# A change to a kernel

A Trainium2 kernel in raw Bass. Each change is traced through the code before it is run; then its result is given, and at the end why.

## The inputs

From the reference program:

~~~python
kernel_name = 'mk_cond_seq_d1_seqx_r2_a484a7'
~~~

The reference program's inputs, by name, type and shape:

~~~text
x: float32 [16, 512, 512]
itok_B_0_2: int32 [16]
L0_cond_w1_nr: float32 [512, 512]
L0_cond_b1_nr: float32 [512]
L0_cond_w2_nr: float32 [512, 512]
L0_cond_b2_nr: float32 [512]
L0_cond_w1_tsr: float32 [512, 512]
L0_cond_b1_tsr: float32 [512]
L0_cond_w2_tsr: float32 [512, 512]
L0_cond_b2_tsr: float32 [512]
L0_cond_w1_sr: float32 [512, 1024]
L0_cond_b1_sr: float32 [1024]
L0_cond_w2_sr: float32 [1024, 512]
L0_cond_b2_sr: float32 [512]
L0_cond_w3_sr: float32 [512, 512]
L0_cond_b3_sr: float32 [512]
L0_cond_gamma: float32 [512]
L0_cond_beta: float32 [512]
~~~

## The kernel

This version passes the check below.

~~~python
from contextlib import ExitStack
import concourse.bass as bass
from concourse import mybir
P = 128
NBATCH = 16
T = 512
H = 512
HC = H // P
TT = T // P
EPS = 1e-5
NR, TSR, SR, NONE = 0, 1, 2, 3
W1, W2, W3 = {NR: 0, SR: 8, TSR: 28}, {NR: 4, SR: 16, TSR: 32}, {SR: 24}
N_WCHUNK = 36
B1, B2 = {NR: 0, TSR: 4, SR: 8}, {SR: 16}
N_BCOL = 20
R_GAMMA, R_BETA, N_ROW = 3, 4, 5
ITEMS = [("x", 0), ("w", 0), ("x", 1)] + [("w", u) for u in range(1, N_WCHUNK // 2)]
SLOTS = [0, 1, 2, 3, 4, 0, 1, 2, 3, 4] + [0, 1, 2] * 3 + [0]
N_ITEM = len(ITEMS)
Y_ITEMS = 10
NEEDS = {NR: ITEMS.index(("w", 3)) + 1, SR: ITEMS.index(("w", 13)) + 1, TSR: N_ITEM, NONE: N_ITEM}
WOVEN = {NR: (1, 2, 2, 3, 3), SR: (0, 1, 1, 1), TSR: (), NONE: ()}
def item_before(i):
    before = [n for n in range(i) if SLOTS[n] == SLOTS[i]]
    return before[-1] if before else None
def conditional_mlp(nc, x, x_t, cond, weights, bias_cols, rows, out):
    fp32, fp32r, i32 = mybir.dt.float32, mybir.dt.float32r, mybir.dt.int32
    ALU, ACT = mybir.AluOpType, mybir.ActivationFunctionType
    ctx = ExitStack()
    with ctx:
        def sb(name, shape, dt=fp32):
            return ctx.enter_context(nc.sbuf_tensor(name, shape, dt))
        def sem(name):
            return ctx.enter_context(nc.semaphore(name))
        w_hi = sb("w_hi", [P, N_WCHUNK, H], fp32r)
        w_lo = sb("w_lo", [P, N_WCHUNK, H], fp32r)
        stage = sb("stage", [P, 3, 2, T])
        x_hi = sb("x_hi", [P, HC, T], fp32r)
        x_lo = sb("x_lo", [P, HC, T], fp32r)
        g_hi = sb("g_hi", [P, 4, T], fp32r)
        g_lo = sb("g_lo", [P, 4, T], fp32r)
        y = sb("y", [P, TT, H])
        row = sb("row", [P, N_ROW, H])
        bcol = sb("bcol", [P, N_BCOL])
        cond_sb = sb("cond_sb", [1, NBATCH], i32)
        bn = sb("bn", [P, TT, 6])
        mv = sb("mv", [P, TT, 2])
        var_eps = sb("var_eps", [P, TT])
        rstd = sb("rstd", [P, TT])
        power = sb("power", [P, TT])
        bank = [ctx.enter_context(nc.psum_tensor(f"bank{i}", [P, 512], fp32)) for i in range(8)]
        g_hi32 = g_hi[:, :, :].bitcast(fp32)
        x_hi32 = x_hi[:, :, :].bitcast(fp32)
        w_hi32 = w_hi[:, :, :].bitcast(fp32)
        s_const = sem("s_const")
        s_power = sem("s_power")
        s_full = [sem(f"s_full{i}") for i in range(5)]
        s_hi = sem("s_hi")
        s_item = sem("s_item")
        s_xs = sem("s_xs")
        s_stage = sem("s_stage")
        s_h = sem("s_h")
        s_g = sem("s_g")
        s_gs = sem("s_gs")
        s_y = sem("s_y")
        s_acc = sem("s_acc")
        s_row = [sem(f"s_row{t}") for t in range(TT)]
        s_xb = sem("s_xb")
        s_ev = sem("s_ev")
        s_bn = sem("s_bn")
        s_mv = sem("s_mv")
        s_var = sem("s_var")
        s_eps = sem("s_eps")
        s_rstd = sem("s_rstd")
        s_rstd_end = sem("s_rstd_end")
        s_v = sem("s_v")
        s_v_end = sem("s_v_end")
        s_n = sem("s_n")
        s_fin = sem("s_fin")
        s_out = [sem(f"s_out{t}") for t in range(TT)]
        def take(eng, s, n=1):
            eng.wait_ge(s, n)
            eng.sem_inc(s, -n)
        def dispatch(eng, b, body):
            c = eng.value_load(cond_sb[0:1, bass.ds(b, 1)])
            with eng.If(c == NR):
                body(NR)
            with eng.Else():
                with eng.If(c == SR):
                    body(SR)
                with eng.Else():
                    with eng.If(c == TSR):
                        body(TSR)
                    with eng.Else():
                        body(NONE)
        def over_batches(eng, step):
            step(0, True, False)
            with eng.Fori(1, NBATCH - 1) as b:
                step(b, False, False)
            step(NBATCH - 1, False, True)
        def slot(s):
            return stage[:, s, :, :] if s < 3 else y[:, 2 * (s - 3):2 * (s - 3) + 2, :]
        def n_hidden(kind):
            return {NR: 4, TSR: 4, SR: 8, NONE: 0}[kind]
        def hidden_bank(kind, j):
            if kind != SR:
                return j
            return (3, 2)[j] if j < 2 else 4 + (j - 2) % 4
        def first_items(kind, split):
            left = iter(range(NEEDS[NR], N_ITEM))
            for _ in range(NEEDS[kind] - NEEDS[NR]):
                split(next(left))
            def behind(j):
                for n in range(WOVEN[kind][j] if j < len(WOVEN[kind]) else 0):
                    split(next(left))
                if j == n_hidden(kind):
                    for i in left:
                        split(i)
            return behind
        block = ctx.enter_context(nc.Block())
        @block.sync
        def _(eng):
            x_rows = x.rearrange("b (p c) h -> b p c h", c=TT)
            out_rows = out.rearrange("b (p c) h -> b p c h", c=TT)
            x_halves = x_t.rearrange("b f p n -> (b f) p n")
            def load_slot(s, src):
                eng.dma_start(slot(s), src.rearrange("p (c n) -> p c n", c=2)).then_inc(s_full[s], 16)
            def tile_of(dram, b, t):
                return dram[bass.ds(b, 1), :, t, :].rearrange("a p h -> p (a h)")
            def store(b, t):
                take(eng, s_fin)
                eng.dma_start(tile_of(out_rows, b, t), y[:, t, :]).then_inc(s_out[t], 16)
            def load_row(b, t):
                eng.dma_start(y[:, t, :], tile_of(x_rows, b, t)).then_inc(s_row[t], 16)
            for i, (what, n) in enumerate(ITEMS):
                if item_before(i) is not None:
                    eng.wait_ge(s_item, item_before(i) + 1)
                load_slot(SLOTS[i], x_halves[n] if what == "x" else weights[n])
                if i == 4:
                    eng.dma_start(cond_sb[:, :], cond.rearrange("(a b) -> a b", a=1)).then_inc(s_const, 16)
                    eng.dma_start(bcol[:, :], bias_cols).then_inc(s_const, 16)
                    eng.dma_start(row[:, :, :], rows.rearrange("(a r) h -> a r h", a=1).to_broadcast([P, N_ROW, H])).then_inc(s_const, 16)
                if i == Y_ITEMS + 3:
                    eng.wait_ge(s_item, Y_ITEMS)
                    for t in range(TT):
                        load_row(0, t)
            for f in range(2):
                eng.wait_ge(s_item, max(n for n in range(N_ITEM) if SLOTS[n] == f) + 1)
                load_slot(f, x_halves[2 + f])
            def step(b, last=False):
                if not last:
                    for f in range(2):
                        take(eng, s_stage)
                        load_slot(f, x_halves[bass.ds(b * 2 + (2 + f), 1), :, :].rearrange("a p n -> p (a n)"))
                def reload(t):
                    take(eng, s_out[t], 16)
                    load_row(b, t)
                for t in range(TT):
                    store(b - 1, t)
                    if t >= 2:
                        reload(t - 2)
                reload(2)
                reload(3)
            with eng.Fori(1, NBATCH - 1) as b:
                step(b)
            step(NBATCH - 1, True)
            for t in range(TT):
                store(NBATCH - 1, t)
            for t in range(TT):
                take(eng, s_out[t], 16)
        @block.tensor
        def _(eng):
            def product(dst, a_hi, a_lo, b_hi, b_lo, first, final):
                eng.matmul(dst, a_hi, b_hi, start=first, stop=False)
                eng.matmul(dst, a_hi, b_lo, start=False, stop=False)
                return eng.matmul(dst, a_lo, b_hi, start=False, stop=final)
            def layer1(kind, j, staged=False):
                dst, n = bank[hidden_bank(kind, j)][:, :], bass.ts(j % HC, P)
                wide = 2 if kind == SR else 1
                for c in range(HC):
                    if staged and c % 2 == 0:
                        eng.wait_ge(s_item, 2 + c)
                    w = W1[kind] + wide * c + j // HC
                    last = product(dst, w_hi[:, w, n], w_lo[:, w, n], x_hi[:, c, :], x_lo[:, c, :], c == 0, c == HC - 1)
                last.then_inc(s_h, 1)
            def layer2_sr(j, i):
                w, n = W2[SR] + j, bass.ts(i, P)
                return product(bank[i][:, :], w_hi[:, w, n], w_lo[:, w, n], g_hi[:, j % 4, :], g_lo[:, j % 4, :], j == 0, j == 7)
            def last_layer(w, claim):
                def add(j, t):
                    n = bass.ts(t, P)
                    return product(bank[4 + t][:, :], g_hi[:, j, n], g_lo[:, j, n], w_hi[:, w + j, :], w_lo[:, w + j, :], j == 0, j == HC - 1)
                for j in range(2):
                    take(eng, s_gs)
                    for t in range(TT):
                        if claim and j == 0:
                            take(eng, s_acc)
                        add(j, t)
                take(eng, s_gs, 2)
                for t in range(TT):
                    add(2, t)
                    add(3, t).then_inc(s_y, 1)
            def step(b, first, last):
                def body(kind):
                    if not first:
                        for f in range(2):
                            take(eng, s_xs)
                            eng.sem_inc(s_stage, 1)
                    if kind == NONE:
                        return
                    if not (first and kind == NR):
                        eng.wait_ge(s_item, NEEDS[kind])
                    if kind != SR:
                        for j in range(HC):
                            layer1(kind, j, staged=first and kind == NR and j == 0)
                        if first and kind == NR:
                            eng.wait_ge(s_item, NEEDS[NR])
                        last_layer(W2[kind], claim=True)
                        return
                    for j in range(4):
                        if j == 2:
                            take(eng, s_acc, 4)
                        layer1(kind, j)
                    for j in range(6):
                        if j != 1:
                            take(eng, s_gs)
                        for i in range(HC):
                            if j == 0 and i == 2:
                                take(eng, s_gs)
                            layer2_sr(j, i)
                        if j + 4 < 8:
                            layer1(kind, j + 4)
                    take(eng, s_gs, 2)
                    for i in range(HC):
                        layer2_sr(6, i)
                        layer2_sr(7, i).then_inc(s_h, 1)
                    last_layer(W3[SR], claim=False)
                dispatch(eng, b, body)
            eng.wait_ge(s_const, 48)
            eng.sem_inc(s_acc, 4)
            over_batches(eng, step)
        @block.scalar
        def _(eng):
            def hi_slot(s, dst):
                take(eng, s_full[s], 16)
                eng.copy(dst, slot(s)).then_inc(s_hi, 1)
            def split_item(i):
                what, n = ITEMS[i]
                hi_slot(SLOTS[i], (x_hi if what == "x" else w_hi)[:, 2 * n:2 * n + 2, :])
            def gelu(psum, slot, col, landed=1):
                if landed:
                    take(eng, s_h, landed)
                b = bcol[:, col:col + 1]
                eng.activation(g_hi[:, slot, :], psum, ACT.Gelu, bias=b)
                eng.activation(psum, psum, ACT.Gelu, bias=b).then_inc(s_g, 1)
            def step(b, first, last):
                def body(kind):
                    behind = first_items(kind, split_item) if first else None
                    for j in range(n_hidden(kind)):
                        gelu(bank[hidden_bank(kind, j)][:, :], j % 4, B1[kind] + j)
                        if first:
                            behind(j)
                    if first:
                        behind(n_hidden(kind))
                    if not last:
                        for f in range(2):
                            hi_slot(f, x_hi[:, 2 * f:2 * f + 2, :])
                    if kind == SR:
                        for i in range(HC):
                            gelu(bank[i][:, :], i, B2[SR] + i, (1, 1, 2, 0)[i])
                    if last:
                        return
                    for t in range(TT):
                        take(eng, s_v)
                        take(eng, s_rstd)
                        eng.activation(y[:, t, :], y[:, t, :], ACT.Copy, scale=rstd[:, t:t + 1]).then_inc(s_n, 1)
                dispatch(eng, b, body)
            for i in range(NEEDS[NR]):
                split_item(i)
            eng.wait_ge(s_const, 48)
            over_batches(eng, step)
        @block.vector
        def _(eng):
            def lo_slot(s, lo, hi32, c):
                take(eng, s_hi)
                return eng.tensor_tensor(lo[:, c, :], slot(s), hi32[:, c, :], ALU.subtract)
            def split_item(i):
                what, n = ITEMS[i]
                lo, hi32 = (x_lo, x_hi32) if what == "x" else (w_lo, w_hi32)
                lo_slot(SLOTS[i], lo, hi32, slice(2 * n, 2 * n + 2)).then_inc(s_item, 1)
            def lo_chunk(psum, slot):
                take(eng, s_g)
                eng.tensor_tensor(g_lo[:, slot, :], psum, g_hi32[:, slot, :], ALU.subtract).then_inc(s_gs, 1)
            def residual(kind, t):
                take(eng, s_xb)
                if kind != NONE:
                    take(eng, s_y)
                    eng.tensor_tensor(y[:, t, :], bank[4 + t][:, :], y[:, t, :], ALU.add).then_inc(s_ev, 1)
            def stats(kind, t):
                if kind != NONE:
                    take(eng, s_ev)
                    eng.sem_inc(s_acc, 1)
                eng.bn_stats(bn[:, t, :], y[:, t, :]).then_inc(s_bn, 1)
            def moments(kind, t):
                take(eng, s_bn)
                eng.bn_aggr(mv[:, t, :], bn[:, t, :]).then_inc(s_mv, 1)
            def centre(kind, t, done):
                take(eng, s_mv)
                eng.sem_inc(s_var, 1)
                eng.scalar_tensor_tensor(out=y[:, t, :], in0=y[:, t, :], scalar=mv[:, t, 0:1], in1=row[:, R_GAMMA, :],
                                         op0=ALU.subtract, op1=ALU.mult).then_inc(done, 1)
            def finish(t):
                take(eng, s_v_end)
                take(eng, s_rstd_end)
                eng.scalar_tensor_tensor(out=y[:, t, :], in0=y[:, t, :], scalar=rstd[:, t:t + 1], in1=row[:, R_BETA, :],
                                         op0=ALU.mult, op1=ALU.add).then_inc(s_fin, 1)
            def step(b, first, last):
                def body(kind):
                    behind = first_items(kind, split_item) if first else None
                    for j in range(n_hidden(kind)):
                        lo_chunk(bank[hidden_bank(kind, j)][:, :], j % 4)
                        if first:
                            behind(j)
                    if first:
                        behind(n_hidden(kind))
                    if not last:
                        for f in range(2):
                            lo_slot(f, x_lo, x_hi32, slice(2 * f, 2 * f + 2)).then_inc(s_xs, 1)
                    if kind == SR:
                        for i in range(HC):
                            lo_chunk(bank[i][:, :], i)
                    if last:
                        for t in range(TT + 1):
                            if t < TT:
                                residual(kind, t)
                            if t > 0:
                                finish_later = t - 1
                                centre(kind, finish_later, s_v_end)
                            if t < TT:
                                stats(kind, t)
                                moments(kind, t)
                            if t > 0:
                                finish(t - 1)
                        return
                    for t in range(0, TT, 2):
                        residual(kind, t)
                        residual(kind, t + 1)
                        stats(kind, t)
                        stats(kind, t + 1)
                        moments(kind, t)
                        moments(kind, t + 1)
                        centre(kind, t, s_v)
                        centre(kind, t + 1, s_v)
                dispatch(eng, b, body)
            for i in range(NEEDS[NR]):
                split_item(i)
            eng.wait_ge(s_const, 48)
            over_batches(eng, step)
        @block.gpsimd
        def _(eng):
            eng.memset(power[:, :], -0.5).then_inc(s_power, 1)
            eng.wait_ge(s_power, 1)
            eng.wait_ge(s_const, 48)
            def step(b, first, last):
                def body(kind):
                    for t in range(TT):
                        take(eng, s_row[t], 16)
                        if kind == NONE:
                            eng.sem_inc(s_xb, 1)
                        else:
                            eng.tensor_tensor(y[:, t, :], y[:, t, :], row[:, kind, :], ALU.add).then_inc(s_xb, 1)
                dispatch(eng, b, body)
                n = 1 if last else 2
                for t in range(0, TT, n):
                    take(eng, s_var, n)
                    eng.tensor_scalar(var_eps[:, t:t + n], mv[:, t:t + n, 1], EPS, None, ALU.add).then_inc(s_eps, 1)
                    take(eng, s_eps)
                    eng.tensor_tensor(rstd[:, t:t + n], var_eps[:, t:t + n], power[:, t:t + n], ALU.pow).then_inc(
                        s_rstd_end if last else s_rstd, n)
                if not last:
                    for t in range(TT):
                        take(eng, s_n)
                        eng.tensor_tensor(y[:, t, :], y[:, t, :], row[:, R_BETA, :], ALU.add).then_inc(s_fin, 1)
            over_batches(eng, step)
def kernel(x, itok_B_0_2, L0_cond_w1_nr, L0_cond_b1_nr, L0_cond_w2_nr, L0_cond_b2_nr, L0_cond_w1_tsr, L0_cond_b1_tsr,
           L0_cond_w2_tsr, L0_cond_b2_tsr, L0_cond_w1_sr, L0_cond_b1_sr, L0_cond_w2_sr, L0_cond_b2_sr, L0_cond_w3_sr,
           L0_cond_b3_sr, L0_cond_gamma, L0_cond_beta):
    import numpy as np
    import concourse.bacc as bacc
    from concourse.bass_utils import run_bass_kernel_spmd
    x = np.ascontiguousarray(x)
    def by_column(w):
        h, n = w.shape
        return np.asarray(w).reshape(P, HC, n // H, H).transpose(1, 2, 0, 3).reshape(-1, P, H)
    def by_chunk(w):
        return np.asarray(w).reshape(-1, P, H)
    chunks = np.concatenate([
        by_column(L0_cond_w1_nr), by_chunk(L0_cond_w2_nr), by_column(L0_cond_w1_sr), by_chunk(L0_cond_w2_sr),
        by_chunk(L0_cond_w3_sr), by_column(L0_cond_w1_tsr), by_chunk(L0_cond_w2_tsr)])
    arrays = {
        "x": x,
        "x_t": np.ascontiguousarray(
            x.reshape(NBATCH, P, TT, P, HC).transpose(0, 4, 3, 2, 1).reshape(NBATCH, 2, 2, P, T).transpose(0, 1, 3, 2, 4)
        ).reshape(NBATCH, 2, P, 2 * T),
        "cond": np.ascontiguousarray(itok_B_0_2),
        "weights": np.ascontiguousarray(chunks.reshape(N_WCHUNK // 2, 2, P, H).transpose(0, 2, 1, 3)).reshape(-1, P, 2 * H),
        "bias_cols": np.ascontiguousarray(np.concatenate([
            np.asarray(L0_cond_b1_nr), np.asarray(L0_cond_b1_tsr), np.asarray(L0_cond_b1_sr), np.asarray(L0_cond_b2_sr)]).reshape(N_BCOL, P).T),
        "rows": np.stack([np.asarray(a) for a in (L0_cond_b2_nr, L0_cond_b2_tsr, L0_cond_b3_sr, L0_cond_gamma, L0_cond_beta)]),
    }
    nc = bacc.Bacc("TRN2", target_bir_lowering=False, num_devices=1)
    args = [nc.dram_tensor(n, a.shape, mybir.dt.from_np(a.dtype), kind="ExternalInput").ap() for n, a in arrays.items()]
    out = nc.dram_tensor("out", x.shape, mybir.dt.float32, kind="ExternalOutput").ap()
    conditional_mlp(nc, *args, out)
    result = run_bass_kernel_spmd(nc, [arrays], core_ids=[0])
    return result.results[0]["out"]
~~~

## The check

Each version is built for the chip and then run in the instruction-level simulator with its race detector on. The run must end, and the outputs must be finite and agree with the reference within bounds. A version can fail by a data race, a semaphore race, a deadlock, NaN or inf, wrong values, a read of memory that it has not written, or a refusal by the build. The simulator fills memory that was never written with NaN and refuses most reads of bytes that still belong to an earlier tile.

## Change 1, to the kernel above

~~~diff
--- before.py
+++ after.py
@@ -14,15 +14,22 @@
 B1, B2 = {NR: 0, TSR: 4, SR: 8}, {SR: 16}
 N_BCOL = 20
 R_GAMMA, R_BETA, N_ROW = 3, 4, 5
-ITEMS = [("x", 0), ("w", 0), ("x", 1)] + [("w", u) for u in range(1, N_WCHUNK // 2)]
-SLOTS = [0, 1, 2, 3, 4, 0, 1, 2, 3, 4] + [0, 1, 2] * 3 + [0]
-N_ITEM = len(ITEMS)
-Y_ITEMS = 10
-NEEDS = {NR: ITEMS.index(("w", 3)) + 1, SR: ITEMS.index(("w", 13)) + 1, TSR: N_ITEM, NONE: N_ITEM}
-WOVEN = {NR: (1, 2, 2, 3, 3), SR: (0, 1, 1, 1), TSR: (), NONE: ()}
-def item_before(i):
-    before = [n for n in range(i) if SLOTS[n] == SLOTS[i]]
-    return before[-1] if before else None
+PAIRS = {"nr": 0, "sr": 4, "tsr": 14}
+EARLY = [("x0", 0), ("nr", 0), ("x0", 1), ("nr", 1), ("nr", 2), ("nr", 3),
+         ("sr", 0), ("sr", 1), ("sr", 2), ("sr", 3)]
+EARLY_SLOTS = [0, 1, 2, 3, 4, 0, 1, 2, 3, 4]
+N_PROLOGUE = 6
+SR_REST = [("sr", n) for n in range(4, 10)]
+X1, TSR_ALL = [("x1", 0), ("x1", 1)], [("tsr", n) for n in range(4)]
+def late_loads(kind):
+    if kind == NR:
+        return list(zip(X1 + SR_REST + TSR_ALL, [0, 1] + [2, 0, 1, 2, 0, 1] + [2, 0, 1, 2]))
+    return list(zip(SR_REST + TSR_ALL + X1, [2, 0, 1, 2, 0, 1] + [2, 0, 1, 2] + [0, 1]))
+def late_splits(kind):
+    rest = EARLY[N_PROLOGUE:]
+    if kind == NR:
+        return rest[:1], [rest[1:3], rest[3:], [], []], SR_REST[4:]
+    return rest + SR_REST, [[]] * 8, []
 def conditional_mlp(nc, x, x_t, cond, weights, bias_cols, rows, out):
     fp32, fp32r, i32 = mybir.dt.float32, mybir.dt.float32r, mybir.dt.int32
     ALU, ACT = mybir.AluOpType, mybir.ActivationFunctionType
@@ -53,10 +60,14 @@
         x_hi32 = x_hi[:, :, :].bitcast(fp32)
         w_hi32 = w_hi[:, :, :].bitcast(fp32)
         s_const = sem("s_const")
+        s_cond = sem("s_cond")
+        s_bias = sem("s_bias")
+        s_affine = sem("s_affine")
         s_power = sem("s_power")
         s_full = [sem(f"s_full{i}") for i in range(5)]
+        s_tsr = [sem(f"s_tsr{i}") for i in range(4)]
         s_hi = sem("s_hi")
-        s_item = sem("s_item")
+        s_split = {g: sem(f"s_split_{g}") for g in ("x0", "x1", "nr", "sr", "tsr")}
         s_xs = sem("s_xs")
         s_stage = sem("s_stage")
         s_h = sem("s_h")
@@ -70,7 +81,7 @@
         s_bn = sem("s_bn")
         s_mv = sem("s_mv")
         s_var = sem("s_var")
-        s_eps = sem("s_eps")
+        s_own = sem("s_own")
         s_rstd = sem("s_rstd")
         s_rstd_end = sem("s_rstd_end")
         s_v = sem("s_v")
@@ -106,25 +117,25 @@
             if kind != SR:
                 return j
             return (3, 2)[j] if j < 2 else 4 + (j - 2) % 4
-        def first_items(kind, split):
-            left = iter(range(NEEDS[NR], N_ITEM))
-            for _ in range(NEEDS[kind] - NEEDS[NR]):
-                split(next(left))
-            def behind(j):
-                for n in range(WOVEN[kind][j] if j < len(WOVEN[kind]) else 0):
-                    split(next(left))
-                if j == n_hidden(kind):
-                    for i in left:
-                        split(i)
-            return behind
+        def operand(item):
+            group, n = item
+            if group in PAIRS:
+                n += PAIRS[group]
+            c = slice(2 * n, 2 * n + 2)
+            if group in PAIRS:
+                return w_hi[:, c, :], w_lo[:, c, :], w_hi32[:, c, :]
+            return x_hi[:, c, :], x_lo[:, c, :], x_hi32[:, c, :]
+        def slot_of(kind):
+            return {**dict(zip(EARLY, EARLY_SLOTS)), **dict(late_loads(kind))}
         block = ctx.enter_context(nc.Block())
         @block.sync
         def _(eng):
             x_rows = x.rearrange("b (p c) h -> b p c h", c=TT)
             out_rows = out.rearrange("b (p c) h -> b p c h", c=TT)
             x_halves = x_t.rearrange("b f p n -> (b f) p n")
-            def load_slot(s, src):
-                eng.dma_start(slot(s), src.rearrange("p (c n) -> p c n", c=2)).then_inc(s_full[s], 16)
+            eng.dma_start(cond_sb[:, :], cond.rearrange("(a b) -> a b", a=1)).then_inc(s_cond, 16)
+            def load_slot(s, src, full=None):
+                eng.dma_start(slot(s), src.rearrange("p (c n) -> p c n", c=2)).then_inc(full or s_full[s], 16)
             def tile_of(dram, b, t):
                 return dram[bass.ds(b, 1), :, t, :].rearrange("a p h -> p (a h)")
             def store(b, t):
@@ -132,21 +143,38 @@
                 eng.dma_start(tile_of(out_rows, b, t), y[:, t, :]).then_inc(s_out[t], 16)
             def load_row(b, t):
                 eng.dma_start(y[:, t, :], tile_of(x_rows, b, t)).then_inc(s_row[t], 16)
-            for i, (what, n) in enumerate(ITEMS):
-                if item_before(i) is not None:
-                    eng.wait_ge(s_item, item_before(i) + 1)
-                load_slot(SLOTS[i], x_halves[n] if what == "x" else weights[n])
-                if i == 4:
-                    eng.dma_start(cond_sb[:, :], cond.rearrange("(a b) -> a b", a=1)).then_inc(s_const, 16)
+            def load_item(item, s, former):
+                group, n = item
+                if former:
+                    eng.wait_ge(s_split[former[0]], former[1] + 1)
+                load_slot(s, weights[PAIRS[group] + n] if group in PAIRS else x_halves[n + (2 if group == "x1" else 0)],
+                          s_tsr[n] if group == "tsr" else None)
+            def load_broadcast(first, end, s):
+                eng.dma_start(row[:, first:end, :], rows.rearrange("(a r) h -> a r h", a=1)[:, first:end, :].to_broadcast(
+                    [P, end - first, H])).then_inc(s, 16)
+            in_slot = {}
+            for i, (item, s) in enumerate(zip(EARLY, EARLY_SLOTS)):
+                load_item(item, s, in_slot.get(s))
+                in_slot[s] = item
+                if i == 2:
                     eng.dma_start(bcol[:, :], bias_cols).then_inc(s_const, 16)
-                    eng.dma_start(row[:, :, :], rows.rearrange("(a r) h -> a r h", a=1).to_broadcast([P, N_ROW, H])).then_inc(s_const, 16)
-                if i == Y_ITEMS + 3:
-                    eng.wait_ge(s_item, Y_ITEMS)
-                    for t in range(TT):
-                        load_row(0, t)
-            for f in range(2):
-                eng.wait_ge(s_item, max(n for n in range(N_ITEM) if SLOTS[n] == f) + 1)
-                load_slot(f, x_halves[2 + f])
+            def body(kind):
+                held = dict(in_slot)
+                for i, (item, s) in enumerate(late_loads(kind)):
+                    if i == 2:
+                        load_broadcast(0, R_GAMMA, s_bias)
+                        for t in range(TT):
+                            if t % 2 == 0:
+                                y_item = in_slot[3 + t // 2]
+                                eng.wait_ge(s_split[y_item[0]], y_item[1] + 1)
+                            load_row(0, t)
+                    if i == 4:
+                        load_broadcast(R_GAMMA, N_ROW, s_affine)
+                    load_item(item, s, held[s])
+                    held[s] = item
+                for f in range(2):
+                    eng.wait_ge(s_split[held[f][0]], held[f][1] + 1)
+            dispatch(eng, 0, body)
             def step(b, last=False):
                 if not last:
                     for f in range(2):
@@ -179,7 +207,8 @@
                 wide = 2 if kind == SR else 1
                 for c in range(HC):
                     if staged and c % 2 == 0:
-                        eng.wait_ge(s_item, 2 + c)
+                        eng.wait_ge(s_split["x0"], c // 2 + 1)
+                        eng.wait_ge(s_split["nr"], c // 2 + 1)
                     w = W1[kind] + wide * c + j // HC
                     last = product(dst, w_hi[:, w, n], w_lo[:, w, n], x_hi[:, c, :], x_lo[:, c, :], c == 0, c == HC - 1)
                 last.then_inc(s_h, 1)
@@ -208,19 +237,24 @@
                             eng.sem_inc(s_stage, 1)
                     if kind == NONE:
                         return
-                    if not (first and kind == NR):
-                        eng.wait_ge(s_item, NEEDS[kind])
+                    if kind == SR:
+                        eng.wait_ge(s_split["sr"], 4)
+                    if kind == TSR:
+                        eng.wait_ge(s_split["tsr"], 4)
+                    if first and kind != NR:
+                        eng.wait_ge(s_split["x0"], 2)
                     if kind != SR:
                         for j in range(HC):
                             layer1(kind, j, staged=first and kind == NR and j == 0)
-                        if first and kind == NR:
-                            eng.wait_ge(s_item, NEEDS[NR])
+                        if kind == NR:
+                            eng.wait_ge(s_split["nr"], 4)
                         last_layer(W2[kind], claim=True)
                         return
                     for j in range(4):
                         if j == 2:
                             take(eng, s_acc, 4)
                         layer1(kind, j)
+                    eng.wait_ge(s_split["sr"], 8)
                     for j in range(6):
                         if j != 1:
                             take(eng, s_gs)
@@ -234,9 +268,10 @@
                     for i in range(HC):
                         layer2_sr(6, i)
                         layer2_sr(7, i).then_inc(s_h, 1)
+                    eng.wait_ge(s_split["sr"], 10)
                     last_layer(W3[SR], claim=False)
                 dispatch(eng, b, body)
-            eng.wait_ge(s_const, 48)
+            eng.wait_ge(s_cond, 16)
             eng.sem_inc(s_acc, 4)
             over_batches(eng, step)
         @block.scalar
@@ -244,9 +279,8 @@
             def hi_slot(s, dst):
                 take(eng, s_full[s], 16)
                 eng.copy(dst, slot(s)).then_inc(s_hi, 1)
-            def split_item(i):
-                what, n = ITEMS[i]
-                hi_slot(SLOTS[i], (x_hi if what == "x" else w_hi)[:, 2 * n:2 * n + 2, :])
+            def split_item(item, s):
+                hi_slot(s, operand(item)[0])
             def gelu(psum, slot, col, landed=1):
                 if landed:
                     take(eng, s_h, landed)
@@ -255,14 +289,20 @@
                 eng.activation(psum, psum, ACT.Gelu, bias=b).then_inc(s_g, 1)
             def step(b, first, last):
                 def body(kind):
-                    behind = first_items(kind, split_item) if first else None
+                    before, behind, final = late_splits(kind) if first else ([], [[]] * 8, [])
+                    slots = slot_of(kind)
+                    for item in before:
+                        split_item(item, slots[item])
                     for j in range(n_hidden(kind)):
                         gelu(bank[hidden_bank(kind, j)][:, :], j % 4, B1[kind] + j)
-                        if first:
-                            behind(j)
+                        for item in behind[j]:
+                            split_item(item, slots[item])
                     if first:
-                        behind(n_hidden(kind))
-                    if not last:
+                        for item in X1:
+                            split_item(item, slots[item])
+                        for item in SR_REST[:4] if kind == NR else []:
+                            split_item(item, slots[item])
+                    elif not last:
                         for f in range(2):
                             hi_slot(f, x_hi[:, 2 * f:2 * f + 2, :])
                     if kind == SR:
@@ -274,20 +314,22 @@
                         take(eng, s_v)
                         take(eng, s_rstd)
                         eng.activation(y[:, t, :], y[:, t, :], ACT.Copy, scale=rstd[:, t:t + 1]).then_inc(s_n, 1)
+                    for item in final:
+                        split_item(item, slots[item])
                 dispatch(eng, b, body)
-            for i in range(NEEDS[NR]):
-                split_item(i)
-            eng.wait_ge(s_const, 48)
+            for item, s in zip(EARLY[:N_PROLOGUE], EARLY_SLOTS):
+                split_item(item, s)
+            eng.wait_ge(s_const, 16)
+            eng.wait_ge(s_cond, 16)
             over_batches(eng, step)
         @block.vector
         def _(eng):
-            def lo_slot(s, lo, hi32, c):
+            def lo_slot(s, lo, hi32):
                 take(eng, s_hi)
-                return eng.tensor_tensor(lo[:, c, :], slot(s), hi32[:, c, :], ALU.subtract)
-            def split_item(i):
-                what, n = ITEMS[i]
-                lo, hi32 = (x_lo, x_hi32) if what == "x" else (w_lo, w_hi32)
-                lo_slot(SLOTS[i], lo, hi32, slice(2 * n, 2 * n + 2)).then_inc(s_item, 1)
+                return eng.tensor_tensor(lo, slot(s), hi32, ALU.subtract)
+            def split_item(item, s):
+                _, lo, hi32 = operand(item)
+                lo_slot(s, lo, hi32).then_inc(s_split[item[0]], 1)
             def lo_chunk(psum, slot):
                 take(eng, s_g)
                 eng.tensor_tensor(g_lo[:, slot, :], psum, g_hi32[:, slot, :], ALU.subtract).then_inc(s_gs, 1)
@@ -316,16 +358,26 @@
                                          op0=ALU.mult, op1=ALU.add).then_inc(s_fin, 1)
             def step(b, first, last):
                 def body(kind):
-                    behind = first_items(kind, split_item) if first else None
+                    before, behind, final = late_splits(kind) if first else ([], [[]] * 8, [])
+                    slots = slot_of(kind)
+                    for item in before:
+                        split_item(item, slots[item])
                     for j in range(n_hidden(kind)):
                         lo_chunk(bank[hidden_bank(kind, j)][:, :], j % 4)
-                        if first:
-                            behind(j)
+                        for item in behind[j]:
+                            split_item(item, slots[item])
                     if first:
-                        behind(n_hidden(kind))
-                    if not last:
+                        for item in X1:
+                            split_item(item, slots[item])
+                        eng.wait_ge(s_split["x1"], 2)
+                        eng.sem_inc(s_xs, 2)
+                        for item in SR_REST[:4] if kind == NR else []:
+                            split_item(item, slots[item])
+                        eng.wait_ge(s_affine, 16)
+                    elif not last:
                         for f in range(2):
-                            lo_slot(f, x_lo, x_hi32, slice(2 * f, 2 * f + 2)).then_inc(s_xs, 1)
+                            c = slice(2 * f, 2 * f + 2)
+                            lo_slot(f, x_lo[:, c, :], x_hi32[:, c, :]).then_inc(s_xs, 1)
                     if kind == SR:
                         for i in range(HC):
                             lo_chunk(bank[i][:, :], i)
@@ -351,36 +403,50 @@
                         moments(kind, t + 1)
                         centre(kind, t, s_v)
                         centre(kind, t + 1, s_v)
+                    for item in final:
+                        split_item(item, slots[item])
                 dispatch(eng, b, body)
-            for i in range(NEEDS[NR]):
-                split_item(i)
-            eng.wait_ge(s_const, 48)
+            for item, s in zip(EARLY[:N_PROLOGUE], EARLY_SLOTS):
+                split_item(item, s)
+            eng.wait_ge(s_cond, 16)
             over_batches(eng, step)
         @block.gpsimd
         def _(eng):
             eng.memset(power[:, :], -0.5).then_inc(s_power, 1)
             eng.wait_ge(s_power, 1)
-            eng.wait_ge(s_const, 48)
+            eng.wait_ge(s_cond, 16)
+            eng.wait_ge(s_bias, 16)
             def step(b, first, last):
                 def body(kind):
+                    def split_tsr():
+                        for item in TSR_ALL:
+                            hi, lo, hi32 = operand(item)
+                            s = slot_of(kind)[item]
+                            eng.wait_ge(s_tsr[item[1]], 16)
+                            eng.tensor_copy(hi, slot(s)).then_inc(s_own, 1)
+                            take(eng, s_own)
+                            eng.tensor_tensor(lo, slot(s), hi32, ALU.subtract).then_inc(s_split["tsr"], 1)
                     for t in range(TT):
                         take(eng, s_row[t], 16)
                         if kind == NONE:
                             eng.sem_inc(s_xb, 1)
                         else:
                             eng.tensor_tensor(y[:, t, :], y[:, t, :], row[:, kind, :], ALU.add).then_inc(s_xb, 1)
-                dispatch(eng, b, body)
-                n = 1 if last else 2
-                for t in range(0, TT, n):
-                    take(eng, s_var, n)
-                    eng.tensor_scalar(var_eps[:, t:t + n], mv[:, t:t + n, 1], EPS, None, ALU.add).then_inc(s_eps, 1)
-                    take(eng, s_eps)
-                    eng.tensor_tensor(rstd[:, t:t + n], var_eps[:, t:t + n], power[:, t:t + n], ALU.pow).then_inc(
-                        s_rstd_end if last else s_rstd, n)
-                if not last:
-                    for t in range(TT):
+                    if first and kind != NR:
+                        split_tsr()
+                    n = 1 if last else 2
+                    for t in range(0, TT, n):
+                        take(eng, s_var, n)
+                        eng.tensor_scalar(var_eps[:, t:t + n], mv[:, t:t + n, 1], EPS, None, ALU.add).then_inc(s_own, 1)
+                        take(eng, s_own)
+                        eng.tensor_tensor(rstd[:, t:t + n], var_eps[:, t:t + n], power[:, t:t + n], ALU.pow).then_inc(
+                            s_rstd_end if last else s_rstd, n)
+                    for t in range(0 if last else TT):
                         take(eng, s_n)
                         eng.tensor_tensor(y[:, t, :], y[:, t, :], row[:, R_BETA, :], ALU.add).then_inc(s_fin, 1)
+                    if first and kind == NR:
+                        split_tsr()
+                dispatch(eng, b, body)
             over_batches(eng, step)
 def kernel(x, itok_B_0_2, L0_cond_w1_nr, L0_cond_b1_nr, L0_cond_w2_nr, L0_cond_b2_nr, L0_cond_w1_tsr, L0_cond_b1_tsr,
            L0_cond_w2_tsr, L0_cond_b2_tsr, L0_cond_w1_sr, L0_cond_b1_sr, L0_cond_w2_sr, L0_cond_b2_sr, L0_cond_w3_sr,
~~~

### Trace

1. The diff, hunk by hunk.
- Constants: ITEMS, SLOTS, NEEDS and WOVEN become PAIRS, EARLY, `late_loads` and `late_splits`.
- Semaphores: adds s_cond, s_bias, s_affine, s_tsr[4], s_split per group and s_own; drops s_item and s_eps.
- Helpers: `operand` and `slot_of` replace `first_items`.
- Sync: the cond DMA moves to the front on s_cond. bcol is loaded at i == 2 on s_const. `row` is split into rows 0..2 (s_bias) and 3..4 (s_affine). The late loads sit in a body under `dispatch(eng, 0, body)`.
- Tensor: waits on s_split groups, and on s_cond instead of s_const.
- Scalar and vector: split lists per kind, X1 in step 0, final items at the end, new head waits.
- GpSimd: splits the TSR weights itself, and the rstd code moves inside body.

2. Weight indices. "nr" pairs 0..3 are chunks 0..7, "sr" pairs 4..13 are chunks 8..27, and "tsr" pairs 14..17 are chunks 28..35. W1[SR]=8 needs sr0..3 (wait 4), W2[SR]=16 needs sr4..7 (wait 8), W3=24 needs sr8,9 (wait 10). TSR waits 4. All agree.

3. Slot order for NR. After EARLY, slots 0..4 hold nr3, sr0, sr1, sr2, sr3. Late: x1_0 to slot 0 (nr>=4), x1_1 to slot 1 (sr>=1), then sr4 to slot 2 (sr>=2), sr5 to slot 0 (x1>=1), sr6 to slot 1 (x1>=2), sr7 to slot 2 (sr>=5), sr8 to slot 0 (sr>=6), sr9 to slot 1 (sr>=7). The TSR loads wait for sr>=8, 9, 10 and tsr>=1. The scalar order is sr0, sr1, sr2, sr3, x1_0, x1_1, sr4..sr7, then sr8, sr9 last. Per slot that is the load order, so each `take(eng, s_full[s], 16)` meets its own DMA. TSR loads use s_tsr and leave s_full alone.

4. Can NR stall? The rows wait for sr>=3 and sr>=4, supplied behind hidden chunks 0 and 1, before any residual. GpSimd reaches `split_tsr()` after four s_n takes, which depend on the vector and scalar work of batch 0, not on a store. sr8 and sr9 follow that same work. Sync ends at tsr>=2 and tsr>=3 and then stores batch 0. No cycle appears.

5. Can SR, TSR or NONE stall? Scalar splits sr0..sr9 first. X1 is loaded last and needs tsr>=2 and tsr>=3. GpSimd splits TSR right after its row additions, which need only s_row and s_bias. Tensor of kind TSR waits tsr>=4; tsr3 needs only tsr>=1. X1 splits follow the hidden chunks. This also progresses.

6. Are x_hi and x_lo overwritten too early by X1? The last gelu takes s_h after the last layer1, and the X1 splits come behind it in both queues. For NONE no matmul reads them. Closed.

7. Later batches of kind NR have no wait on nr before layer1. Tensor has by then taken s_xs, which vector raises after `eng.wait_ge(s_split["x1"], 2)`. Vector's nr splits stand ahead of those in its strict FIFO. Closed.

8. Row data. GpSimd waits 16 on s_bias before rows 0..2. Vector waits `eng.wait_ge(s_affine, 16)` in step 0 before centre reads row 3. GpSimd reads row 4 only after s_n, which descends from s_v and so from that vector wait. bcol is read by scalar alone after `eng.wait_ge(s_const, 16)`. y slots 3 and 4 are overwritten only after sr2 and sr3 are split. Closed.

9. GpSimd operands: stage slots, w_hi and w_lo are all SBUF, never PSUM. The copy raises s_own and is taken before the subtraction reads `hi32`. s_own is reused for eps on the same engine with each increment taken first, so only one is outstanding.

10. cond_sb. The writer is `eng.dma_start(cond_sb[:, :], ...).then_inc(s_cond, 16)` on sync. Readers are every `value_load(cond_sb[0:1, ...])` in `dispatch`. Tensor, scalar, vector and gpsimd each have `eng.wait_ge(s_cond, 16)` before the first dispatch. Sync is a new reader through `dispatch(eng, 0, body)`; formerly it had no dispatch. Which wait precedes it on sync?

11. Sync's waits before that dispatch come from EARLY only: i=5 waits x0>=1, i=6 nr>=1, i=7 x0>=2, i=8 nr>=2, i=9 nr>=3. These are raised by vector's prologue splits, which stand before vector's own s_cond wait. Scalar's prologue copies also stand before its s_cond wait. So none of the five carries the completion of the cond DMA.

12. Could issue order rescue it? The prologue shows x0_0, x0_1, nr0, nr1 and nr2 landed, all issued later on the same queue. "DMA: Bandwidth & Descriptors" in the Trainium skill says completion is not FIFO per issuing engine, and that the ordering available is the completion semaphore at its full count. The order is therefore not established, and the register read and the DMA write of cond_sb are unordered. All kinds and schedules contain the pair, since the dispatch is unconditional.

13. Effect in timing. The small cond transfer is issued first, and several large loads plus splits pass before the read, so the value read is probably right. Wrong values or NaN are less likely than a report of the unordered pair.

14. Weighing: slots, weights, rows and progress close. The remaining fault is sync's read of cond_sb with no s_cond wait, present on every schedule. The forecast is a data race on cond_sb between its load and sync's `value_load`. The residual doubt is whether the detector orders DMAs of one queue or tracks this register load.

Verdict before the run: it fails with a data race (chance of passing: 17 in 100).

### Result

The version passed the check.

## Why change 1 passed

A near version failed with a semaphore race:

~~~text
SemaphoreRace: Pool (I-3820) waits for semaphore $105 s_full0 >= 16 but is not ordered after Activation (I-2013) (decremented it to 0), which can make it false again: on hardware the wait may pass before that, after it, or never.
~~~

From that version to this one:

~~~diff
--- before.py
+++ after.py
@@ -66,4 +66,5 @@
         s_power = sem("s_power")
         s_full = [sem(f"s_full{i}") for i in range(5)]
+        s_tsr = [sem(f"s_tsr{i}") for i in range(4)]
         s_hi = sem("s_hi")
         s_split = {g: sem(f"s_split_{g}") for g in ("x0", "x1", "nr", "sr", "tsr")}
@@ -134,6 +135,6 @@
             x_halves = x_t.rearrange("b f p n -> (b f) p n")
             eng.dma_start(cond_sb[:, :], cond.rearrange("(a b) -> a b", a=1)).then_inc(s_cond, 16)
-            def load_slot(s, src):
-                eng.dma_start(slot(s), src.rearrange("p (c n) -> p c n", c=2)).then_inc(s_full[s], 16)
+            def load_slot(s, src, full=None):
+                eng.dma_start(slot(s), src.rearrange("p (c n) -> p c n", c=2)).then_inc(full or s_full[s], 16)
             def tile_of(dram, b, t):
                 return dram[bass.ds(b, 1), :, t, :].rearrange("a p h -> p (a h)")
@@ -147,5 +148,6 @@
                 if former:
                     eng.wait_ge(s_split[former[0]], former[1] + 1)
-                load_slot(s, weights[PAIRS[group] + n] if group in PAIRS else x_halves[n + (2 if group == "x1" else 0)])
+                load_slot(s, weights[PAIRS[group] + n] if group in PAIRS else x_halves[n + (2 if group == "x1" else 0)],
+                          s_tsr[n] if group == "tsr" else None)
             def load_broadcast(first, end, s):
                 eng.dma_start(row[:, first:end, :], rows.rearrange("(a r) h -> a r h", a=1)[:, first:end, :].to_broadcast(
@@ -421,5 +423,5 @@
                             hi, lo, hi32 = operand(item)
                             s = slot_of(kind)[item]
-                            take(eng, s_full[s], 16)
+                            eng.wait_ge(s_tsr[item[1]], 16)
                             eng.tensor_copy(hi, slot(s)).then_inc(s_own, 1)
                             take(eng, s_own)
~~~

The place most likely to break is the counting of loads that two engines consume. Activation empties `s_full[0]` with `take(eng, s_full[s], 16)`, while Pool splits the TSR items from the same stage slots. The passing version gives each TSR load its own semaphore, `s_tsr[n] if group == "tsr" else None`. Pool only waits, `eng.wait_ge(s_tsr[item[1]], 16)`, and nothing decrements it.

The near version had `take(eng, s_full[s], 16)` there. The message names the Pool wait on `s_full0` and Activation's decrement to 0, with no order between them. In kind NR, for example, sr8 and tsr1 both use slot 0, and Activation takes sr8 only after its last `y` activation. Pool could meet sr8's 16 first. The message does not name the branch, so that pairing is likely. The deciding rule comes from the message: a wait and a decrement that can make it false must be ordered with each other.

Sync's unguarded read of `cond_sb` also holds. The x0_0 load, issued later on the same queue, has 128 partitions, so k = 16. By the Trainium skill ("DMA: Bandwidth & Descriptors"), each engine's increment lands after every earlier write from that engine. `s_split["x0"]` at 1 therefore implies that cond has landed. How the simulator models this is not printed.

On a chip. No chip run of this version is shown, and a pass in the simulator leaves that open.

The trace in hindsight. Steps 11 and 12 went wrong. Step 11 says of sync's EARLY waits that "none of the five carries the completion of the cond DMA", and step 12 took "completion is not FIFO per issuing engine" as the whole rule. The page's example is a later k = 1 DMA after an earlier k = 16 one. Here it is the reverse: the small cond load comes first, and the x0_0 load then uses all 16 engines. Counting k for `slot(s)`, whose outer dimension is P = 128, and reading the sentence on strongly ordered increments would have given the chain: full 16, Activation copy, Vector subtract, `s_split["x0"]`, sync. Steps 13 and 14 inherit the error.

Step 3 closed the near version's risk in one clause, "TSR loads use s_tsr and leave s_full alone", without testing a shared count. Its slots and wait values recount correctly. The residual doubt of step 14, about the detector, should have weighed more.

To carry over. Where a DMA's own semaphore is not waited on, count the engines of a later load from the same sync or scalar queue that is waited on: a full count over all 16 covers earlier writes, a smaller k covers only those of the engines it uses. When a second engine starts consuming staged loads, check that it does not take from a semaphore that the first one decrements.
